# Row sums of the first query tile's attention: two of eight head pairs moved to GpSimd accumulators, with the V-ring prefetch and the last-block high/low split rescheduled

A Trainium2 kernel in raw Bass for eight cores, reviewed for correctness before it was run.

## The reference

~~~python
import numpy as np
import jax
import jax.numpy as jnp
def _softmax(x, axis=-1):
    return jax.nn.softmax(x, axis=axis)
def _gelu(x):
    return jax.nn.gelu(x, approximate=True)
def _silu(x):
    return jax.nn.silu(x)
def _sigmoid(x):
    return jax.nn.sigmoid(x)
def _layernorm(x, axis=-1, eps=1e-5):
    m = jnp.mean(x, axis=axis, keepdims=True)
    v = jnp.var(x, axis=axis, keepdims=True)
    return (x - m) / jnp.sqrt(v + eps)
def _scatter_add(tgt, idx, src, axis=0):
    return tgt.at[idx].add(src)
def _segment_sum(src, seg, n):
    return jax.ops.segment_sum(src, seg, n)
kernel_name = 'mk_sandwich_d1_jaxref_1024_84814b'
def setup_inputs(seed: int = 0):
    np.random.seed(seed)
    _w = jnp.asarray
    def _L0_attn_setup():
        import jax, jax.numpy as jnp
        import numpy as np
        HIDDEN = 1024
        HEADS = 16
        HEAD_DIM = HIDDEN // HEADS
        SCALE = HEAD_DIM ** (-0.5)
        EPS = 1e-06
        key = jax.random.key(seed)
        k1, k2, k3, k4, k5 = jax.random.split(key, 5)
        B, S = (2, 2048)
        std = HIDDEN ** (-0.5)
        return {'x': jax.random.normal(k1, (B, S, HIDDEN), dtype=jnp.float32), 'Wq': jax.random.normal(k2, (HIDDEN, HIDDEN), dtype=jnp.float32) * std, 'Wk': jax.random.normal(k3, (HIDDEN, HIDDEN), dtype=jnp.float32) * std, 'Wv': jax.random.normal(k4, (HIDDEN, HIDDEN), dtype=jnp.float32) * std, 'Wo': jax.random.normal(k5, (HIDDEN, HIDDEN), dtype=jnp.float32) * std}
    _L0_attn_in = _L0_attn_setup()
    def _L0_ffn_setup():
        import jax, jax.numpy as jnp
        import numpy as np
        D_IN, D_HID = (1024, 4096)
        def _ternary(key, shape):
            return jax.random.randint(key, shape, -1, 2).astype(jnp.float32)
        def _tlin(x, w, s):
            return jnp.einsum('bsi,oi->bso', x, w) * s
        key = jax.random.key(seed)
        ks = jax.random.split(key, 12)
        inv = lambda fan: 1.0 / np.sqrt(fan).astype(np.float32)
        return {'x': jax.random.normal(ks[0], (4, 2048, D_IN), dtype=jnp.float32), 'w1_w': _ternary(ks[1], (D_HID, D_IN)), 'w1_s': jax.random.uniform(ks[2], (D_HID,), dtype=jnp.float32) * inv(D_IN), 'w2_w': _ternary(ks[3], (D_HID, D_IN)), 'w2_s': jax.random.uniform(ks[4], (D_HID,), dtype=jnp.float32) * inv(D_IN), 'h1_w': _ternary(ks[5], (D_HID, D_HID)), 'h1_s': jax.random.uniform(ks[6], (D_HID,), dtype=jnp.float32) * inv(D_HID), 'h2_w': _ternary(ks[7], (D_HID, D_HID)), 'h2_s': jax.random.uniform(ks[8], (D_HID,), dtype=jnp.float32) * inv(D_HID), 'w3_w': _ternary(ks[9], (D_IN, D_HID)), 'w3_s': jax.random.uniform(ks[10], (D_IN,), dtype=jnp.float32) * inv(D_HID)}
    _L0_ffn_in = _L0_ffn_setup()
    _d = {
        "L0_attn_x": _L0_attn_in["x"],
        "L0_attn_Wq": _L0_attn_in["Wq"],
        "L0_attn_Wk": _L0_attn_in["Wk"],
        "L0_attn_Wv": _L0_attn_in["Wv"],
        "L0_attn_Wo": _L0_attn_in["Wo"],
        "L0_ffn_w1_w": _L0_ffn_in["w1_w"],
        "L0_ffn_w1_s": _L0_ffn_in["w1_s"],
        "L0_ffn_w2_w": _L0_ffn_in["w2_w"],
        "L0_ffn_w2_s": _L0_ffn_in["w2_s"],
        "L0_ffn_h1_w": _L0_ffn_in["h1_w"],
        "L0_ffn_h1_s": _L0_ffn_in["h1_s"],
        "L0_ffn_h2_w": _L0_ffn_in["h2_w"],
        "L0_ffn_h2_s": _L0_ffn_in["h2_s"],
        "L0_ffn_w3_w": _L0_ffn_in["w3_w"],
        "L0_ffn_w3_s": _L0_ffn_in["w3_s"],
    }
    _x0 = _d["L0_attn_x"]
    _d["L0_attn_x"] = jax.random.normal(jax.random.fold_in(jax.random.key(seed), 1), (2, 8192, 1024), dtype=_x0.dtype)
    del _x0
    return _d
def reference(L0_attn_x, L0_attn_Wq, L0_attn_Wk, L0_attn_Wv, L0_attn_Wo, L0_ffn_w1_w, L0_ffn_w1_s, L0_ffn_w2_w, L0_ffn_w2_s, L0_ffn_h1_w, L0_ffn_h1_s, L0_ffn_h2_w, L0_ffn_h2_s, L0_ffn_w3_w, L0_ffn_w3_s):
    def _L0_attn_ref(x, Wq, Wk, Wv, Wo):
        import jax, jax.numpy as jnp
        import numpy as np
        HIDDEN = 1024
        HEADS = 16
        HEAD_DIM = HIDDEN // HEADS
        SCALE = HEAD_DIM ** (-0.5)
        EPS = 1e-06
        B, S, H = x.shape
        def proj(W):
            y = jnp.einsum('bsh,oh->bso', x, W)
            return y.reshape(B, S, HEADS, HEAD_DIM).transpose(0, 2, 1, 3)
        q, k, v = (proj(Wq), proj(Wk), proj(Wv))
        scores = jnp.einsum('bhqd,bhkd->bhqk', q, k) * SCALE
        w = jax.nn.sigmoid(scores)
        w = w / (w.sum(axis=-1, keepdims=True) + EPS)
        out = jnp.einsum('bhqk,bhkd->bhqd', w, v)
        out = out.transpose(0, 2, 1, 3).reshape(B, S, H)
        return jnp.einsum('bsh,oh->bso', out, Wo)
    def _L0_ffn_ref(x, w1_w, w1_s, w2_w, w2_s, h1_w, h1_s, h2_w, h2_s, w3_w, w3_s):
        import jax, jax.numpy as jnp
        import numpy as np
        D_IN, D_HID = (1024, 4096)
        def _ternary(key, shape):
            return jax.random.randint(key, shape, -1, 2).astype(jnp.float32)
        def _tlin(x, w, s):
            return jnp.einsum('bsi,oi->bso', x, w) * s
        h = jax.nn.silu(_tlin(x, w1_w, w1_s)) * _tlin(x, w2_w, w2_s)
        h = jax.nn.gelu(_tlin(h, h1_w, h1_s), approximate=False)
        h = jax.nn.gelu(_tlin(h, h2_w, h2_s), approximate=False)
        return _tlin(h, w3_w, w3_s)
    x = L0_attn_x
    x = x + _layernorm(_L0_attn_ref(_layernorm(x, axis=-1), L0_attn_Wq, L0_attn_Wk, L0_attn_Wv, L0_attn_Wo), axis=-1)
    x = x + _layernorm(_L0_ffn_ref(_layernorm(x, axis=-1), L0_ffn_w1_w, L0_ffn_w1_s, L0_ffn_w2_w, L0_ffn_w2_s, L0_ffn_h1_w, L0_ffn_h1_s, L0_ffn_h2_w, L0_ffn_h2_s, L0_ffn_w3_w, L0_ffn_w3_s), axis=-1)
    return x
~~~

## The kernel before

This version passed the check below.

Parts that the change does not touch are left out, as marked.

~~~python
import numpy as np
from contextlib import ExitStack
import concourse.bass as bass
import concourse.mybir as mybir
from concourse.bass_utils import run_bass_kernel_spmd
F32 = mybir.dt.float32
BF16 = mybir.dt.bfloat16
AF = mybir.ActivationFunctionType
ALU = mybir.AluOpType
D, NH, DH, NCD, DHID, NCH = 1024, 16, 64, 8, 4096, 32
S_ALL, T_OWN = 8192, 2048
QT = 512
NQT = T_OWN // QT
BLK = 512
NBLK = S_ALL // BLK
NKC = S_ALL // 128
CK = 1024
NCK = S_ALL // CK
EPS_LN = 1e-5
EPS_ATT = 1e-6
ATT_SCALE = DH ** -0.5
INV_SQRT2 = 0.7071067811865476
WO0, W12_0, H1_0, H2_0, W3_0, NWB = 0, 2, 18, 50, 82, 90
ENGS = ("pe", "act", "dve", "sy", "gp")
class Item:
    def __init__(self, cost, fn, blk=None, last=False):
        self.w, self.fn, self.blk, self.last = cost, fn, blk, last
class Builder:
# ... lines 29 to 34 left out
    def sem(self, name):
        self.sems[name] = self.ctx.enter_context(self.nc.semaphore(name))
        self.cnt[name] = 0
        return name
    def emit(self, eng, fn, waits=(), inc=None, n=1):
        need = {}
        for s, v in waits:
            if v > self.waited[eng].get(s, 0):
                need[s] = max(v, need.get(s, 0))
        self.waited[eng].update(need)
        wl = [(self.sems[s], v) for s, v in need.items()]
        if inc is None:
            inc = eng
        self.cnt[inc] += n
        h = self.sems[inc]
        def closure(e, fn=fn, wl=wl, h=h, n=n):
            for hw, v in wl:
                e.wait_ge(hw, v)
            fn(e).then_inc(h, n)
        self.streams[eng].append(closure)
        return (inc, self.cnt[inc])
    def dma(self, eng, dst, src, sem, waits=()):
        return self.emit(eng, lambda e: e.dma_start(dst, src), waits, inc=sem, n=16)
    def act(self, out, in_, func, waits, **more):
        return self.emit("act", lambda e: e.activation(out, in_, func, **more), waits)
    def now(self, *engs):
        return [(s, self.cnt[s]) for s in engs if self.cnt[s] > 0]
    def put_off(self, ticks, fn):
# ... lines 63 to 76 left out
    def tensors(self):
        nc = self.nc
        def din(n, s):
            return nc.dram_tensor(n, s, F32, kind="ExternalInput").ap()
# ... lines 81 to 88 left out
        self.out = nc.dram_tensor("out", [NQT, NCD, 128, QT], F32, kind="ExternalOutput").ap()
        self.K_sc = nc.dram_tensor("K_sc", [NCD, 128, S_ALL], BF16).ap()
        self.V_sc = nc.dram_tensor("V_sc", [NCD, 128, S_ALL], BF16).ap()
        self.Q_sc = nc.dram_tensor("Q_sc", [NQT, NCD, 128, QT], BF16).ap()
        self.y1_sc = nc.dram_tensor("y1_sc", [NQT, NCD, 128, QT], F32).ap()
        self.slab = self.ctx.enter_context(nc.sbuf_tensor("slab", [128, 207 * 1024], mybir.dt.uint8))
        self.base = nc.sbuf_base - 207 * 1024
        P = self.place
# ... lines 97 to 104 left out
        o += 4
        self.obuf = P("obuf", NCD * QT, BF16, o)
        o += 8
        self.qring = [P(f"qring{i}", QT, BF16, o + i) for i in range(2)]
        o += 2
        small = o
        def sm(name, cols, dtype=F32):
            nonlocal small
            t = P(name, cols, dtype, small)
            small += -(-cols * (4 if dtype == F32 else 2) // 32) * 32 / 1024
            return t
        self.onesb = sm("onesb", 128, BF16)
        self.onesf = sm("onesf", 128)
        self.idt = sm("idt", 128)
        self.rk, self.rv = sm("rk", NKC), sm("rv", NKC)
        self.s1b, self.s2b = sm("s1b", NCH), sm("s2b", NCH)
        self.hs1b, self.hs2b = sm("hs1b", NCH), sm("hs2b", NCH)
        self.he1, self.he2 = sm("he1", NCH), sm("he2", NCH)
        self.hh1, self.hh2 = sm("hh1", NCH), sm("hh2", NCH)
        self.s3b = sm("s3b", 8)
        self.epsl = sm("epsl", 8)
        self.mva = sm("mva", 2 * NKC)
        self.bns = [sm(f"bns{i}", 12) for i in range(2)]
        self.dg = [sm(f"dg{i}", 128) for i in range(2)]
        o = 43.0
        assert small <= o, small
        b = o
        self.wf = {}
        self.wbf = {n: P(n + "b", NCD * D, BF16, b + 16 * i) for i, n in enumerate(("wq", "wk", "wv"))}
        self.xTb = [P(f"xTb{i}", NCD * BLK, BF16, b + 48 + 8 * i) for i in range(2)]
        self.xrb = [P(f"xrb{i}", D, F32, b + 64 + 4 * i) for i in range(2)]
        self.kblk = [P(f"kblk{i}", NCD * BLK, BF16, b + 72 + 8 * i) for i in range(2)]
        self.vblk = [P(f"vblk{i}", NCD * BLK, BF16, b + 88 + 8 * i) for i in range(2)]
        self.oacc = P("oacc", NCD * QT, F32, b + 104)
        self.rsacc = P("rsacc", NCD // 2 * 1024, F32, b + 120)
        self.rs64 = P("rs64", NCD // 2 * QT, F32, b + 136)
        self.q0 = P("q0", NCD * QT, BF16, b + 152)
        self.qst = [P("qst0", QT, BF16, b + 160), P("qst1", QT, BF16, b + 163)]
        self.Rb = [P("Rb0", QT, F32, b + 161), P("Rb1", QT, F32, 24)]
        self.stgB = P("stgB", NCD * D, F32, b + 88)
        self.stgA = P("stgA", NCD * D, F32, b + 120)
        self.io = [P(f"io{i}", QT, F32, b + 2 * i) for i in range(4)]
        self.y1b = P("y1b", NCD * QT, BF16, b + 8)
        self.ln2 = P("ln2", NCD * QT, BF16, b + 8)
        self.wring = [P(f"wring{i}", 4096, BF16, b + 16 + 8 * i) for i in range(3)]
        self.tmp = [P(f"tmp{i}", QT, F32, b + 40 + 2 * i) for i in range(4)]
        self.asq = P("asq", NCD * 2 * QT, BF16, b + 48)
        self.y1 = P("y1", NCD * QT, F32, b + 48)
        self.kring = [P(f"kring{i}", CK, BF16, b + 64 + 2 * i) for i in range(4)]
        self.fb1 = P("fb1", NCH * QT, BF16, b + 72)
        self.fb2 = P("fb2", NCH * QT, BF16, b + 104)
        self.f = P("f", NCD * QT, BF16, b + 104)
        self.fsq = P("fsq", NCD * QT, BF16, b + 112)
        self.tmp += [P(f"tmp{i}", QT, F32, b + 136 + 2 * (i - 4)) for i in (4, 5)]
        self.y1sq = [P(f"y1sq{i}", QT, BF16, b + (140 + i if i < 4 else 156 + i)) for i in range(NCD)]
        self.vring = [P(f"vring{i}", CK, BF16, b + 144 + 2 * i) for i in range(4)]
        self.lnm = [P(f"lnm{i}", QT, F32, b + 152 + 2 * i) for i in range(2)]
        self.lnr = [P(f"lnr{i}", QT, F32, b + 156 + 2 * i) for i in range(2)]
        self.rsx = P("rsx", QT, F32, b + 154)
        self.xs = [P(f"xs{i}", QT, F32, b + (64 if i < 4 else 136) + 2 * i) for i in range(NCD)]
        self.qst8 = [P(f"qst8_{i}", QT, BF16, 12 + i) for i in range(8)]
        ps = lambda n, c: self.ctx.enter_context(nc.psum_tensor(n, [128, c], F32))
        self.psS = ps("psS", 2048)
        self.psO = ps("psO", 512)
        self.psF = [ps(f"psF{i}", 512) for i in range(3)]
    def semaphores(self):
        names = ["pe", "act", "dve", "gp", "ld_c", "ld_wf0", "ld_wf1", "ld_wf2", "ld_wf3", "ld_wv0", "ld_wv1", "ld_wv2",
                 "ld_wv3", "ld_wq0", "ld_wq1", "ld_wq2", "ld_wq3",
                 "ld_x0", "ld_x1", "ld_r0", "ld_r1", "ld_w0", "ld_w1", "ld_w2",
                 "ld_k0", "ld_k1", "ld_k2", "ld_k3", "ld_v0", "ld_v1", "ld_v2", "ld_v3", "ld_q0", "ld_q1",
                 "ld_i0", "ld_i1", "ld_i2", "ld_i3", "st_k0", "st_k1", "st_v0", "st_v1", "st_q0", "st_q1", "st_q2", "st_q3", "st_q4", "st_q5", "st_q6", "st_q7", "st_y",
# ... lines 176 to 188 left out
    def start(self):
        E = self.emit
        self.fq, self.f_free = [0, 1, 2], [[], [], []]
        E("gp", lambda e: e.memset(self.onesb[:], 1.0))
        E("gp", lambda e: e.memset(self.onesf[:], 1.0))
        self.ones_ok = [E("gp", lambda e: e.memset(self.epsl[:], EPS_LN))]
        self.xfree = [[], []]
        self.load_x(0)
# ... lines 197 to 241 left out
    def fold(self, stg, dst, toks, slot):
# ... lines 243 to 252 left out
        for g in range(4):
            sums = bass.AP(self.psS, o + g * 256, [[2048, 128], [0, NCD], [1, 256]])
            cols = lambda t, g=g: bass.AP(t, g * 256, [[NCD * D, 128], [D, NCD], [1, 256]])
            toks.append(self.emit("dve", lambda e, sums=sums, cols=cols: e.scalar_tensor_tensor(
                cols(dst), sums, -1.0 / D, cols(stg), ALU.mult, ALU.add), [last]))
        self.s_free[slot] = [toks[-1]]
        return toks
    def load_x(self, b, waits=()):
        p = b % 2
        src = self.xT[b if b < NBLK else b - NBLK + 2]
        self.xtok[b] = self.dma("gp", self.xTb[p][:], src, f"ld_x{p}", self.xfree[p] + list(waits))
    def load_r(self, t):
        p = t % 2
        self.xr_tok[t] = self.dma("sy", self.xrb[p][:], self.xr[t], f"ld_r{p}", self.rfree[p])
    def stats_tile(self, t):
        p = t % 2
        E = self.emit
        for h in range(2):
            E("dve", lambda e, h=h: e.bn_stats(self.bns[p][:, h * 6:h * 6 + 6],
                                               self.xrb[p][:, h * 512:h * 512 + 512]), [self.xr_tok[t]])
        self.rfree[p] = self.now("dve")
        if t + 2 < NKC:
            self.load_r(t + 2)
        self.var_ok = E("dve", lambda e: e.bn_aggr(self.mva[:, 2 * t:2 * t + 2], self.bns[p][:, 0:12]),
                        self.now("dve"))
    def stats_rows(self, t0, t1):
        var = bass.AP(self.mva, 2 * t0 + 1, [[2 * NKC, 128], [2, t1 - t0]])
# ... lines 280 to 284 left out
    def proj_items(self, pos):
        E = self.emit
# ... lines 287 to 381 left out
        if pos < NBLK:
            for oc in range(NCD):
                items.append(Item(8, lambda oc=oc: k_item(oc)))
            for tk in range(4):
                for oh in range(2):
                    items.append(Item(8, lambda tk=tk, oh=oh: v_item(tk, oh)))
        if pos < 2 or pos >= NBLK:
            items += [Item(0, r_a), Item(0, r_b), Item(0, r_c)]
            for oc in range(NCD):
                items.append(Item(8, lambda oc=oc: q_item(oc)))
        return items
    def x_done(self, b):
        self.xfree[b % 2] = self.now("pe")
        if b + 2 < NBLK + 2:
            self.load_x(b + 2)
    def att_batch(self, kt, koff, k_w, vt, voff, v_w, q_ap, q_w, kcg, first, last, add, done, evac=None,
                  rs=None):
        E = self.emit
        rs = rs or (first, last)
        w = self.wn % 3
        self.wn += 1
        sig = []
        for j in range(2):
            def mm(e, j=j):
# ... lines 406 to 413 left out
            self.s_free[j] = [a]
            sig.append(a)
        s_tok = t
        prev, self.pend = self.pend, None
        if prev is not None:
            prev()
        def pv():
            def mm(e):
                for j in range(2):
                    for h in range(2):
                        i = e.matmul(self.psO[h * 64:h * 64 + 64, :],
                                     vt[:, voff + j * 128 + h * 64: voff + j * 128 + h * 64 + 64],
                                     self.wtil[w][:, j * 1024 + h * 512: j * 1024 + h * 512 + 512],
                                     start=(first and j == 0), stop=(last and j == 1))
                    if add is None:
                        for h in range(2):
                            i = e.matmul(self.psF[bk][h * 64:h * 64 + 64, :], self.onesb[:, 0:64],
                                         self.wtil[w][:, j * 1024 + h * 512: j * 1024 + h * 512 + 512],
                                         start=(rs[0] and j == 0), stop=(rs[1] and j == 1))
                return i
            fw = []
            if add is None:
                if rs[0]:
                    self.rs_bank, fw = self.bank()
                bk = self.rs_bank
            t = E("pe", mm, [sig[1]] + v_w + (self.o_free if first else []) + fw)
            if evac is not None:
                evac(t)
            d = None
            if add is not None:
                d = add(self.wtil[w], sig)
            self.w_free[w] = [t] + ([d] if d else [])
            done(t, d)
        self.pend = pv
        return s_tok
    def att_close(self):
        prev, self.pend = self.pend, None
        if prev is not None:
            prev()
    def adds(self, dst, fresh):
        def add(wt, sig):
            E = self.emit
            if fresh:
                return E("dve", lambda e: e.tensor_tensor(dst, wt[:, 0:1024], wt[:, 1024:2048], ALU.add),
                         [sig[1]] + self.acc_w)
            d = E("dve", lambda e: e.tensor_tensor(dst, dst, wt[:, 0:1024], ALU.add), [sig[0]] + self.now("dve"))
            return E("dve", lambda e: e.tensor_tensor(dst, dst, wt[:, 1024:2048], ALU.add), [sig[1], d])
        return add
    def normalise(self, hp, sums, s_w, o_src, o_w, more=None):
        E = self.emit
        st = {}
        def high():
            st["a"] = self.act(self.rhi[:], sums, AF.Copy, s_w + self.rh_free)
        def low():
            st["d"] = E("dve", lambda e: e.tensor_tensor(self.rlo[:], sums, self.rhi[:], ALU.subtract),
                        [st["a"]] + self.rh_free)
            self.acc_w = [st["a"], st["d"]]
        def total():
            bk, fw = self.bank()
            def mm(e):
                for h in range(2):
                    for s, r in enumerate((self.rhi, self.rlo)):
                        i = e.matmul(self.psF[bk][h * 64:h * 64 + 64, :], self.onesb[:, 0:64],
                                     r[:, h * 512:h * 512 + 512], start=(s == 0), stop=(s == 1))
                return i
            t = E("pe", mm, [st["a"], st["d"]] + fw)
            self.rh_free = [t]
            if more is None:
                r = E("dve", lambda e: e.tensor_scalar_add(self.rec[:], self.psF[bk][:], EPS_ATT),
                      [t] + self.rec_free)
            else:
                r = E("dve", lambda e: e.scalar_tensor_tensor(self.rec[:], self.psF[bk][:], EPS_ATT, more,
                                                              ALU.add, ALU.add), [t] + self.rec_free)
            self.give(bk, [r])
            st["r"] = r
        def divide():
            r = E("dve", lambda e: e.reciprocal(self.rec[:], self.rec[:]), [st["r"]])
            r = E("dve", lambda e: e.tensor_mul(self.obuf[:, hp * QT:(hp + 1) * QT], o_src, self.rec[:]),
                  [r] + o_w + self.ob_free)
            self.rec_free = [r]
            self.otmp_free = [r]
            self.ob_ok = [r]
            self.n_norm += 1
        for k, fn in enumerate((high, low, total, divide)):
            self.put_off(k + 1, fn)
    def att0_block(self, b):
        E = self.emit
        p = b % 2
        end = b == NBLK - 1
        for hp in range(NCD):
            on_pe = hp % 2 == 1
            dst = (self.rs64[:, hp // 2 * QT:(hp // 2 + 1) * QT] if on_pe else
                   self.rsacc[:, hp // 2 * 1024:(hp // 2 + 1) * 1024])
            o = self.oacc[:, hp * QT:(hp + 1) * QT]
            def plus(s, ps, t):
                if b == 0:
                    return E("dve", lambda e: e.tensor_copy(s, ps[:]), [t] + self.acc_w)
                return E("dve", lambda e: e.tensor_tensor(s, s, ps[:], ALU.add), [t])
            def evac(t, hp=hp, dst=dst, on_pe=on_pe, o=o, plus=plus):
                if end:
                    finish(t, hp, dst, on_pe, o, plus)
                    return
                self.o_free = [plus(o, self.psO, t)]
                if on_pe:
                    self.give(self.rs_bank, [plus(dst, self.psF[self.rs_bank], t)])
                if hp == NCD - 1:
                    self.vfree[p] = [t, self.v_st[b]]
            def done(t, d, hp=hp):
                if d is not None:
                    self.rs_tok[hp] = [d]
            def finish(t, hp, dst, on_pe, o, plus):
                bk = self.rs_bank
                if not on_pe:
                    def mm(e):
                        for h in range(2):
                            for s, r in enumerate((self.rhi, self.rlo)):
                                i = e.matmul(self.psF[bk][h * 64:h * 64 + 64, :], self.onesb[:, 0:64],
                                             r[:, h * 512:h * 512 + 512], start=False, stop=(s == 1))
                        return i
                    t2 = E("pe", mm, self.hl_ok)
                    self.rh_free = [t2]
                d = plus(o, self.psO, t)
                self.o_free = [d]
                if on_pe:
                    r = E("dve", lambda e: e.scalar_tensor_tensor(self.rec[:], self.psF[bk][:], EPS_ATT, dst,
                                                                  ALU.add, ALU.add), [t] + self.rec_free)
                else:
                    r = E("dve", lambda e: e.tensor_scalar_add(self.rec[:], self.psF[bk][:], EPS_ATT),
                          [t2] + self.rec_free)
                self.give(bk, [r])
                r = E("dve", lambda e: e.reciprocal(self.rec[:], self.rec[:]), [r])
                r = E("dve", lambda e: e.tensor_mul(self.obuf[:, hp * QT:(hp + 1) * QT], o, self.rec[:]), [r, d])
                self.rec_free = [r]
                self.ob_ok = [r]
                self.n_norm += 1
            for g in range(2):
                if end and g == 0 and not on_pe:
                    a = self.act(self.rhi[:], dst, AF.Copy, self.rs_tok[hp] + self.rh_free)
                    d = E("dve", lambda e, dst=dst: e.tensor_tensor(self.rlo[:], dst, self.rhi[:], ALU.subtract),
                          [a] + self.rh_free)
                    self.hl_ok = [a, d]
                kc = b * 4 + g * 2
                add = None if on_pe or end else self.adds(dst, b == 0 and g == 0)
                t = self.att_batch(self.kblk[p], hp * BLK + g * 256, self.k_ok[b], self.vblk[p], hp * BLK + g * 256,
                                   self.v_ok[b], self.q0[:, hp * QT:(hp + 1) * QT], self.q0_ok, kc,
                                   g == 0, g == 1, add, done, evac if g == 1 else None,
                                   (g == 0, g == 1 and on_pe) if end else None)
                self.kfree[p] = [t, self.k_st[b]]
                yield
    def chunk_order(self):
        for q in range(1, NQT):
            for hp in range(NCD):
                for ck in range(NCK):
                    yield q, hp, ck
    def load_kv(self, kind):
        n = self.kvn[kind]
        if n >= len(self.chunks):
            return
        self.kvn[kind] += 1
        q, hp, ck = self.chunks[n]
        s = n % 4
        ring, src, free = ((self.kring, self.K_sc, self.kr_free) if kind == "k" else
                           (self.vring, self.V_sc, self.vr_free))
        st = self.k_st if kind == "k" else self.v_st
        b1 = (ck + 1) * CK // BLK - 1
        w = free[s] + [st[b1], st[b1 - 1]]
        self.kv_tok[kind, n] = self.dma("sy", ring[s][:], src[hp, :, ck * CK:(ck + 1) * CK], f"ld_{kind}{s}", w)
    def load_q(self, n):
        if n >= (NQT - 1) * NCD:
            return
        q, hp = 1 + n // NCD, n % NCD
        self.q_tok[n] = self.dma("sy", self.qring[n % 2][:], self.Q_sc[q, hp], f"ld_q{n % 2}",
                                 self.qr_free[n % 2] + sum(self.qst_free, []))
    def att_rest(self, n_pe):
        n = 0
        for c, (q, hp, ck) in enumerate(self.chunks):
            qn = (q - 1) * NCD + hp
            s = c % 4
            acc = self.acc[qn % 2]
            for g in range(4):
                kc = ck * 8 + g * 2
                first, last = kc == 0, kc == NKC - 2
                on_pe, n = n < n_pe, n + 1
                def done(t, d, c=c, s=s, g=g, last=last, hp=hp, acc=acc, qn=qn, close=(n == n_pe)):
                    if close:
                        a = self.act(self.rsx[:], self.psF[self.rs_bank][:], AF.Copy, [t])
                        self.give(self.rs_bank, [a])
                        self.rsx_ok = [a]
                    if g == 3:
                        self.vr_free[s] = [t]
                        self.load_kv("v")
                    if last:
                        a = self.act(self.otmp[:], self.psO[:], AF.Copy, [t] + self.otmp_free)
                        self.o_free = [a]
                        if qn == 0:
                            self.normalise(hp, acc[:], [d] + self.rsx_ok, self.otmp[:], [a], self.rsx[:])
                        else:
                            self.normalise(hp, acc[:], [d], self.otmp[:], [a])
                t = self.att_batch(self.kring[s], g * 256, [self.kv_tok["k", c]], self.vring[s], g * 256,
                                   [self.kv_tok["v", c]], self.qring[qn % 2][:], [self.q_tok[qn]], kc,
                                   first, last, None if on_pe else self.adds(acc[:], first or n == n_pe + 1), done,
                                   None, (first, n == n_pe))
                if g == 3:
                    self.kr_free[s] = [t]
                    self.load_kv("k")
                if last:
                    self.qr_free[qn % 2] = [t]
                    self.load_q(qn + 2)
                yield
    def load_w(self):
        if not self.w_order or not self.w_slots:
            return
        blk = self.w_order.pop(0)
        s = self.w_slots.pop(0)
        t = self.dma("gp", self.wring[s][:], self.wb[blk[1]], f"ld_w{s}", self.wr_free[s])
        self.w_at[blk] = (s, t)
    def w_use(self, blk):
        s, t = self.w_at[blk]
        return self.wring[s], [t]
    def w_done(self, blk):
        s, _ = self.w_at.pop(blk)
        self.wr_free[s] = self.now("pe")
        self.w_slots.append(s)
        self.load_w()
    def ln_items(self, a_of, sq_of, ready, k, lag, load):
        E = self.emit
        def sums():
# ... lines 641 to 651 left out
            m, r = self.lnm[k], self.lnr[k]
            self.ln_ok[k] = None
            st = {}
            def small():
# ... lines 656 to 669 left out
        def all_steps():
            while self.ln_ok[k] is None:
                self.tick()
        self.ln_ready[k] = all_steps
        return [Item(16, sums)]
    def chain_items(self, q):
        E = self.emit
        items = []
        A = lambda c: self.asq[:, c * 1024: c * 1024 + 512]
        SQ = lambda c: self.asq[:, c * 1024 + 512: c * 1024 + 1024]
        xt_of = {}
        end = q == NQT - 1
        lag = (1, 2) if q else (0, 0)
        xs = (lambda c: self.xs[c]) if end else (lambda c: self.io[c % 4])
        def load_all():
            for c in range(NCD):
                xt_of[c] = self.dma("sy", self.xs[c][:], self.xT[q, :, c * QT:(c + 1) * QT],
                                    f"ld_{'kv'[c // 4]}{c % 4}", self.kr_free[c % 4] + self.vr_free[c % 4])
        def load(c):
            if c < NCD and not end:
                i = c % 4
                xt_of[c] = self.dma("sy", self.io[i][:], self.xT[q, :, c * QT:(c + 1) * QT], f"ld_i{i}",
                                    self.io_free[i])
        def wo_item(oc):
            assert self.n_norm == NCD * (q + 1), (q, self.n_norm)
            blk = (q, WO0 + oc // 4)
            wt, ww = self.w_use(blk)
            bk, fw = self.bank()
            def mm(e):
                for ic in range(NCD):
                    i = e.matmul(self.psF[bk][:], wt[:, (oc % 4) * 1024 + ic * 128:(oc % 4) * 1024 + ic * 128 + 128],
                                 self.obuf[:, ic * QT:(ic + 1) * QT], start=(ic == 0), stop=(ic == NCD - 1))
                return i
            t = E("pe", mm, ww + self.ob_ok + fw)
            if oc == 0 and end:
                load_all()
            if oc % 4 == 3:
# ... lines 707 to 718 left out
        def y_item(c):
# ... lines 720 to 732 left out
            load(c + 4)
            self.y_st = d if end else self.dma("sy", self.y1_sc[q, c], y, "st_y", [d])
            def copies():
                a = self.act(self.y1b[:, c * QT:(c + 1) * QT], y, AF.Copy, [d] + self.w12_pe)
# ... lines 737 to 747 left out
        items += self.ln_items(lambda c: self.y1b[:, c * QT:(c + 1) * QT],
                               lambda c: self.y1sq[c][:], all_y, 0, lag, lambda: None)
        def l_item(c):
            if c == 0:
# ... lines 752 to 766 left out
    def w12_items(self, q):
        E = self.emit
        def item(oc):
            blk = (q, W12_0 + oc // 2)
            wt, ww = self.w_use(blk)
            off = (oc % 2) * 2048
            bks = [self.bank(), self.bank()]
            toks = []
            for k in range(2):
                def mm(e, k=k):
                    for ic in range(NCD):
                        i = e.matmul(self.psF[bks[k][0]][:],
                                     wt[:, off + k * 1024 + ic * 128: off + k * 1024 + ic * 128 + 128],
                                     self.ln2[:, ic * QT:(ic + 1) * QT], start=(ic == 0), stop=(ic == NCD - 1))
                    return i
# ... lines 782 to 800 left out
    def h_items(self, q, which):
        E = self.emit
# ... lines 803 to 806 left out
        def item(oc, part):
            blk = (q, base + oc)
            wt, ww = self.w_use(blk)
            if part == 0:
                st["bk"], st["fw"] = self.bank()
            bk = st["bk"]
            rdy = (self.fb1_tok if which == 1 else self.fb2_tok)[part * 8 + 7]
            def mm(e):
                for ic in range(part * 8, part * 8 + 8):
                    i = e.matmul(self.psF[bk][:], wt[:, ic * 128:(ic + 1) * 128], src[:, ic * QT:(ic + 1) * QT],
                                 start=(ic == 0), stop=(ic == NCH - 1))
                return i
# ... lines 819 to 827 left out
            def product():
                s, (u, uw) = hold["s"], self.tslot()
                d = E("dve", lambda e: e.scalar_tensor_tensor(self.tmp[u][:], self.tmp[s][:], 1.0, self.psF[bk][:],
                                                              ALU.add, ALU.mult), [hold["a"]] + uw)
                self.t_free[s] = [d]
                self.give(bk, [d])
# ... lines 834 to 847 left out
    def w3_items(self, q):
        E = self.emit
        items = []
        st = {}
        def item(oc, part):
            blk = (q, W3_0 + oc)
            wt, ww = self.w_use(blk)
            if part == 0:
                st["bk"], st["fw"] = self.bank()
            bk = st["bk"]
            rdy = self.fb1_tok[part * 8 + 7]
            def mm(e):
                for ic in range(part * 8, part * 8 + 8):
                    i = e.matmul(self.psF[bk][:], wt[:, ic * 128:(ic + 1) * 128], self.fb1[:, ic * QT:(ic + 1) * QT],
                                 start=(ic == 0), stop=(ic == NCH - 1))
                return i
# ... lines 864 to 867 left out
            self.fb1_free = [t]
            self.f_ok = None
            def out():
                a = self.act(self.f[:, oc * QT:(oc + 1) * QT], self.psF[bk][:], AF.Copy, [t],
# ... lines 872 to 881 left out
    def final_items(self, q):
        E = self.emit
        F = lambda c: self.f[:, c * QT:(c + 1) * QT]
        yt_of = {}
        end = q == NQT - 1
        def load(c):
            if c < NCD and not end:
                yt_of[c] = self.dma("sy", self.io[c % 4][:], self.y1_sc[q, c], f"ld_i{c % 4}",
                                    self.io_free[c % 4] + self.y_all[q])
        items = self.ln_items(F, lambda c: self.fsq[:, c * QT:(c + 1) * QT], lambda: self.f_ok, 1, (0, 1),
                              lambda: [load(c) for c in range(4)])
        def item(c):
# ... lines 894 to 901 left out
            d = E("dve", lambda e: e.tensor_mul(tt[:], tt[:], self.lnr[1][:]), [d])
            y = self.y1[:, c * QT:(c + 1) * QT] if end else self.io[i][:]
            d = E("dve", lambda e: e.tensor_add(y, tt[:], y), [d] + ([] if end else [yt_of[c]]))
            self.t_free[ts] = [d]
            self.mr_free[1] = [d]
# ... lines 907 to 911 left out
    def merge(self, items, att, n):
        alike = not any(i.w for i in items)
        total = len(items) if alike else sum(i.w for i in items)
        done = made = 0
# ... lines 916 to 922 left out
    def build(self):
# ... lines 924 to 926 left out
        self.r_ok = {}
        self.pend, self.steps, self.ticks = None, [], 0
        self.ln_ready = [None, None]
        self.wn = self.tn = self.idn = self.n_norm = 0
        self.s_free, self.w_free, self.o_free = [[], []], [[], [], []], []
        self.t_free = [[] for _ in range(6)]
        self.rh_free = self.rec_free = self.otmp_free = self.ob_free = []
        self.acc_w = []
        self.kfree, self.vfree = [[], []], [[], []]
        self.rb_ok, self.rb_free = [[], []], [[], []]
# ... lines 937 to 940 left out
        self.start()
        self.acc_w = self.w_ok["wv"] + self.w_ok["wq"]
        spans = {b: (2, 4 * b + 8, 4 * b + 16) for b in range(2, 14, 2)}
        spans[1] = (1, 8, 16)
        todo = []
        for b in range(1, NBLK):
            items = self.proj_items(b)
            if b in spans:
                n, t0, t1 = spans[b]
                todo = [list(range(t0, t1))[i::n] for i in range(n)]
                todo = [list(x) for x in np.array_split(np.arange(t0, t1), n)]
                rows = (t0, t1)
            if todo:
                part = todo.pop(0)
                st = [Item(0, lambda t=int(t): self.stats_tile(t)) for t in part]
                if not todo:
                    st.append(Item(0, lambda r=rows: self.stats_rows(*r)))
                out = []
                for i, it in enumerate(items):
                    out.append(it)
                    lo, hi = i * len(st) // len(items), (i + 1) * len(st) // len(items)
                    out += st[lo:hi]
                items = out
            if b == NBLK - 1:
                kept = [self.proj_items(NBLK), self.proj_items(NBLK + 1)]
                for i, its in enumerate(kept):
                    for j in range(3):
                        items.insert(3 + 6 * i + 2 * j, its[j])
            self.merge(items, self.att0_block(b - 1), 16)
            if b == 14:
                self.chunks = list(self.chunk_order())
                self.kvn, self.kv_tok, self.q_tok = {"k": 0, "v": 0}, {}, {}
                self.kr_free = [self.rfree[0] + self.rfree[1] for _ in range(4)]
                self.vr_free = [list(self.w_ok["wq"]) for _ in range(4)]
                self.qr_free = [[], []]
                for _ in range(4):
                    self.load_kv("k")
                    self.load_kv("v")
                self.load_q(0)
                self.load_q(1)
        pd = self.now("pe")
        self.wr_free = [list(pd) for _ in range(3)]
        self.w_slots, self.w_at = [0, 1, 2], {}
        chain = [self.chain_items(q) for q in range(NQT)]
        last = [self.final_items(q) for q in range(NQT)]
        spans = []
        cur = []
        for q in range(NQT):
            cur += self.mix(self.w12_items(q), last[q - 1] if q else [], 2) + self.h_items(q, 1)
            h2, w3 = self.h_items(q, 2), self.w3_items(q)
            if q == NQT - 1:
                cur += h2 + w3 + last[q]
                break
            wo, ln_a, ys, ln_b, ls = self.parts(chain[q + 1])
            cur += h2[:92]
            spans.append(cur)
            for it in h2[100:] + w3[:24]:
                it.w = 3
            cur = h2[92:100] + wo[:4] + h2[100:104] + wo[4:] + h2[104:112] + ln_a
            cur += self.mix(h2[112:], ys, 2) + w3[:3] + ln_b + self.mix(w3[3:22], ls, 2) + w3[22:]
        spans.append(cur)
        order = []
        for it in chain[0] + sum(spans, []):
            if it.blk is not None and it.blk not in order:
                order.append(it.blk)
        self.w_order = order
        for _ in range(3):
            self.load_w()
        self.merge(kept[0][3:] + kept[1][3:], self.att0_block(NBLK - 1), 16)
        n_pe = 22
        att = self.att_rest(n_pe)
        for _ in range(2):
            next(att)
        p0 = self.now("pe", "act", "dve") + [self.k_st[NBLK - 1], self.k_st[NBLK - 2],
                                             self.v_st[NBLK - 1], self.v_st[NBLK - 2]] + sum(self.qst_free, [])
        self.asq_free = list(p0)
# ... lines 1017 to 1021 left out
        self.y_all, self.fb1_tok, self.fb2_tok = {}, {}, {}
        self.acc_w = list(p0)
        wo, ln_a, ys, ln_b, ls = self.parts(chain[0])
        for part, n in ((wo, 4), (ln_a, 3), (ys, 5), (ln_b, 3), (ls, 5)):
            self.merge(part, att, n)
        per = NKC // 2 * NCD
        for i, part in enumerate(spans):
            self.merge(part, att, per - n_pe if i == 0 else per if i < 3 else 0)
            if i < 3:
                self.put_off(1, self.att_close)
        assert not self.steps
        self.fin = [(s, self.cnt[s]) for s in self.cnt if self.cnt[s] > 0]
    def parts(self, chain):
# ... lines 1035 to 1044 left out
    def realize(self):
        fin = [(self.sems[s], v) for s, v in self.fin]
        with self.nc.Block() as blk:
# ... lines 1048 to 1066 left out
            def _(g):
                for fn in self.streams["gp"]:
                    fn(g)
        self.ctx.close()
# ... lines 1071 to 1123 left out
~~~

## The change

While projections are interleaved with attention for query tile 0, head pairs 1, 3, 5 and 7 had their softmax-style denominators summed by extra matmuls on the PE. The change leaves only pairs 1 and 5 there. Pairs 3 and 7 are summed on the otherwise idle GpSimd into two new fp32 accumulators, `rsgp`. These share bytes with the V ring, so the first four V chunks are now loaded in the last block, once each accumulator has been split into `rhi`/`rlo`. That split moves from the first to the second half of each head pair, because head pairs that need it can now be adjacent.

~~~diff
--- before.py
+++ after.py
@@ -136,9 +136,10 @@
         self.kblk = [P(f"kblk{i}", NCD * BLK, BF16, b + 72 + 8 * i) for i in range(2)]
         self.vblk = [P(f"vblk{i}", NCD * BLK, BF16, b + 88 + 8 * i) for i in range(2)]
         self.oacc = P("oacc", NCD * QT, F32, b + 104)
         self.rsacc = P("rsacc", NCD // 2 * 1024, F32, b + 120)
-        self.rs64 = P("rs64", NCD // 2 * QT, F32, b + 136)
+        self.rs64 = P("rs64", NCD // 4 * QT, F32, b + 136)
+        self.rsgp = [P(f"rsgp{i}", 1024, F32, b + 144 + 4 * i) for i in range(2)]
         self.q0 = P("q0", NCD * QT, BF16, b + 152)
         self.qst = [P("qst0", QT, BF16, b + 160), P("qst1", QT, BF16, b + 163)]
         self.Rb = [P("Rb0", QT, F32, b + 161), P("Rb1", QT, F32, 24)]
         self.stgB = P("stgB", NCD * D, F32, b + 88)
@@ -449,11 +450,17 @@
     def att_close(self):
         prev, self.pend = self.pend, None
         if prev is not None:
             prev()
-    def adds(self, dst, fresh):
+    def adds(self, dst, fresh, eng="dve"):
         def add(wt, sig):
             E = self.emit
+            if fresh and eng == "gp":
+                return E("gp", lambda e: e.tensor_tensor(dst, wt[:, 0:1024], wt[:, 1024:2048], ALU.add),
+                         [sig[1]] + self.acc_w)
+            if eng == "gp":
+                d = E("gp", lambda e: e.tensor_tensor(dst, dst, wt[:, 0:1024], ALU.add), [sig[0]] + self.now("gp"))
+                return E("gp", lambda e: e.tensor_tensor(dst, dst, wt[:, 1024:2048], ALU.add), [sig[1], d])
             if fresh:
                 return E("dve", lambda e: e.tensor_tensor(dst, wt[:, 0:1024], wt[:, 1024:2048], ALU.add),
                          [sig[1]] + self.acc_w)
             d = E("dve", lambda e: e.tensor_tensor(dst, dst, wt[:, 0:1024], ALU.add), [sig[0]] + self.now("dve"))
@@ -500,11 +507,15 @@
         E = self.emit
         p = b % 2
         end = b == NBLK - 1
         for hp in range(NCD):
-            on_pe = hp % 2 == 1
-            dst = (self.rs64[:, hp // 2 * QT:(hp // 2 + 1) * QT] if on_pe else
-                   self.rsacc[:, hp // 2 * 1024:(hp // 2 + 1) * 1024])
+            on_pe = hp % 4 == 1
+            if on_pe:
+                dst = self.rs64[:, hp // 4 * QT:(hp // 4 + 1) * QT]
+            elif hp % 2:
+                dst = self.rsgp[hp // 4][:]
+            else:
+                dst = self.rsacc[:, hp // 2 * 1024:(hp // 2 + 1) * 1024]
             o = self.oacc[:, hp * QT:(hp + 1) * QT]
             def plus(s, ps, t):
                 if b == 0:
                     return E("dve", lambda e: e.tensor_copy(s, ps[:]), [t] + self.acc_w)
@@ -546,15 +557,19 @@
                 self.rec_free = [r]
                 self.ob_ok = [r]
                 self.n_norm += 1
             for g in range(2):
-                if end and g == 0 and not on_pe:
+                if end and g == 1 and not on_pe:
                     a = self.act(self.rhi[:], dst, AF.Copy, self.rs_tok[hp] + self.rh_free)
                     d = E("dve", lambda e, dst=dst: e.tensor_tensor(self.rlo[:], dst, self.rhi[:], ALU.subtract),
                           [a] + self.rh_free)
                     self.hl_ok = [a, d]
+                    if hp % 2:
+                        for i in range(2):
+                            self.vr_free[hp // 4 * 2 + i] = [a, d]
+                            self.load_kv("v")
                 kc = b * 4 + g * 2
-                add = None if on_pe or end else self.adds(dst, b == 0 and g == 0)
+                add = None if on_pe or end else self.adds(dst, b == 0 and g == 0, "gp" if hp % 2 else "dve")
                 t = self.att_batch(self.kblk[p], hp * BLK + g * 256, self.k_ok[b], self.vblk[p], hp * BLK + g * 256,
                                    self.v_ok[b], self.q0[:, hp * QT:(hp + 1) * QT], self.q0_ok, kc,
                                    g == 0, g == 1, add, done, evac if g == 1 else None,
                                    (g == 0, g == 1 and on_pe) if end else None)
@@ -974,9 +989,8 @@
                 self.vr_free = [list(self.w_ok["wq"]) for _ in range(4)]
                 self.qr_free = [[], []]
                 for _ in range(4):
                     self.load_kv("k")
-                    self.load_kv("v")
                 self.load_q(0)
                 self.load_q(1)
         pd = self.now("pe")
         self.wr_free = [list(pd) for _ in range(3)]
~~~

## The check

The check is the build for the chip, then a run in the instruction-level simulator with its race detector on. The run must end, and the outputs must be finite and agree with the reference within bounds. The ways it can end:

A. it passes
B. a data race: two accesses to the same memory (SBUF, PSUM or DRAM) that nothing orders, a PSUM bank conflict among them
C. a semaphore race: a wait that different increments can meet, or an increment or clear that is not ordered with a wait and can change what the wait sees
D. deadlock or hang: instructions wait on each other for ever, whether the build finds the cycle, the simulator stops, or the run times out
E. NaN or inf turns up in an output or on the way
F. wrong values: finite, but they differ from the reference by more than the check allows
G. a read of memory that was never written or still holds another tile's data, or an access out of bounds
H. the build refuses the kernel: no space, an operand or instruction that the hardware rules do not allow, or a check of the builder such as low-precision accumulation
I. the chip stops the program with an error

## The review, before the run

**Layout.** With offsets in KiB past `b`, `rs64` shrinks to 2·512·4 bytes and covers 136–140. `rsgp[0]` covers 144–148 and `rsgp[1]` covers 148–152; `q0` starts at 152. The indices fit:
- `hp // 4` gives 0 and 1 for pairs 1 and 5 in `rs64`.
- `hp // 4` gives 0 and 1 for pairs 3 and 7 in `rsgp`.
- `hp // 2` gives 0 to 3 for the even pairs in `rsacc`.

Other tenants of 144–152 are `stgA` (120–152), `vring[0..3]` and, in the last chain only, `xs[4..7]`.

**`stgA` to `rsgp`.** The first GpSimd write waits `[sig[1]] + self.acc_w`. At that point `acc_w` is `w_ok["wv"] + w_ok["wq"]`, the guard `rsacc` already has. The old V loads into these bytes relied on `w_ok["wq"]` alone.

**`rsgp` to `vring`.** This place deserves the least trust. `vring[0]` and `vring[1]` lie on `rsgp[0]`, and `vring[2]` and `vring[3]` on `rsgp[1]`.
- The eager `self.load_kv("v")` after block 14 is gone; left in, it would have overwritten live sums.
- At hp 3, `hp // 4 * 2 + i` frees slots 0 and 1, and `kvn["v"]` is 0 then 1, so `n % 4` matches. At hp 7 it is slots 2 and 3 with n = 2 and 3.
- Each load waits `[a, d]`, the ACT copy and the DVE subtract. These are the accumulator's only remaining readers.
- `a` waits `rs_tok[hp]`, the last GpSimd add, so the write is ordered through ACT.
- All four `kv_tok["v", c]` exist before `att_rest` starts. The waited `v_st` entries are blocks 0–7, stored long before.

**GpSimd adds.** The first add waits `sig[0]` and `self.now("gp")`; the second waits `sig[1]` and `d`. Read-modify-write of `dst` across Q7 cores is therefore semaphore-ordered. `d` goes into `w_free[w]`, so the sigmoid cannot reuse `wtil` early. Only that engine increments `gp`; its DMAs use `ld_x*` and `ld_w*`. `p0` omits `gp`, but both `rsgp` and `wtil` are released by tokens that already cover it.

**High/low split.** `pv` of (hp, 1), and with it `finish(hp)`, is emitted inside the next pair's g = 0 `att_batch`. With pairs 2, 3, 4 and 6, 7 now adjacent, a split at g = 0 would replace `rhi` and `hl_ok` before `finish` of the preceding pair. At g = 1 the order is:
- split(2) at (2,1), then `finish(2)` at (3,0);
- split(3) at (3,1), waiting `rh_free = [t2]` from `finish(2)`, then `finish(3)` at (4,0);
- the same order for 6 and 7, with `finish(7)` emitted by the first `att_rest` batch.

Each `finish` therefore sees its own `hl_ok`. `rs_tok[7]` from block 14 is set at block 15's (0,0) and read at (7,1).

**PSUM.** `rs_bank` is taken in `pv` of g = 0 and returned in `finish` or `evac`, as before. Fewer pairs hold a bank in blocks 0–14. The accumulation still opens with `rs[0]` and closes with `stop=(s == 1)` for pairs that use the split.

**Deadlock.** Every wait names a token already emitted, so one global order satisfies all in-order streams. The V loads may hold up the sync queue until ACT reaches (7,1), but nothing ACT needs is queued behind them.

**Operands and numerics.** The GpSimd operands are all SBUF tensors, with `dst` the fp32 `rsgp`. Per the Trainium skill's GPSIMD reference, the ordinary elementwise path computes in fp32, and only PSUM is out of reach. `fresh` holds once per pair (b = 0, g = 0), so no sum starts from unwritten bytes. Pairs 3 and 7 now use the same final arithmetic as the even pairs.

**Residual doubt.** The omitted lines could hide another tenant of 144–152 or a different use of `w_free`. The visible code suggests neither.

A 86%, B 5%, C 1%, D 1%, E 1%, F 3%, G 1%, H 2%, I 0%.

Forecast: A.

## The result

The version passed the check. It also gave the right result on a Trainium2 chip.

## An earlier try

An earlier version of this change failed with a data race:

~~~text
RaceCondition: Single-core race (core 0)
WRITE(rhi_48) without proper synchronization with prior op READ(rhi_48) which is DVE instruction #766, but this WRITE is only synchronized with DVE instructions through #764.
Prior Instruction I-35138 : DVE TensorTensor out=[dt.bfloat16@rlo_49_set:[[1024, 128], [1, 1024]]] in=[dt.float32@rsacc_87_set+1024:[[4096, 128], [1, 1024]], dt.bfloat16@rhi_48_set:[[1024, 128], [1, 1024]]] op=AluOpType.subtract  update:S[dve]++1
Current Instruction I-28194 : ACT Activation out=[dt.bfloat16@rhi_48_set:[[1024, 128], [1, 1024]]] in=[dt.float32@rsgp0_89_set:[[1024, 128], [1, 1024]], 0, 1, 0] func=ActivationFunctionType.Copy  update:S[act]++1
~~~

From that version to this one:

~~~diff
--- before.py
+++ after.py
@@ -552,19 +552,19 @@
                     r = E("dve", lambda e: e.tensor_scalar_add(self.rec[:], self.psF[bk][:], EPS_ATT),
                           [t2] + self.rec_free)
                 self.give(bk, [r])
                 r = E("dve", lambda e: e.reciprocal(self.rec[:], self.rec[:]), [r])
                 r = E("dve", lambda e: e.tensor_mul(self.obuf[:, hp * QT:(hp + 1) * QT], o, self.rec[:]), [r, d])
                 self.rec_free = [r]
                 self.ob_ok = [r]
                 self.n_norm += 1
             for g in range(2):
-                if end and g == 0 and not on_pe:
+                if end and g == 1 and not on_pe:
                     a = self.act(self.rhi[:], dst, AF.Copy, self.rs_tok[hp] + self.rh_free)
                     d = E("dve", lambda e, dst=dst: e.tensor_tensor(self.rlo[:], dst, self.rhi[:], ALU.subtract),
                           [a] + self.rh_free)
                     self.hl_ok = [a, d]
                     if hp % 2:
                         for i in range(2):
                             self.vr_free[hp // 4 * 2 + i] = [a, d]
                             self.load_kv("v")
                 kc = b * 4 + g * 2
~~~

## Which parts matter

Each of these was run through the same check:

- the change without its part at lines 504 to 506 (from `on_pe = hp % 2 == 1`) of the kernel before: was refused by the build ("IndexError: slice (Some(1024), Some(1536), None) for dimension 1 is out of range [0, 1024] for [128, 1024] /   line 1084, in build: b.build() /   line 980, in build: self.merge(items, self.att0_block(b - 1), 16)")

## Why

**`rhi`/`rlo` reuse.** This is the place the runs decide. In the last block each pair summed off the PE copies its sums into the single `rhi`, and DVE subtracts that from the sums to make `rlo`. `finish` then multiplies both on the PE.

`finish(hp)` belongs to the `pv` of (hp, 1). `att_batch` holds that in `self.pend` and emits it during the next call, which is (hp+1, 0). Before the change an odd pair on the PE stood between any two splits, so a split at g = 0 found the older `finish` already emitted. Now pairs 2, 3, 4 and pairs 6, 7 split in succession.

The earlier try kept the split at g = 0 and failed:
- The prior DVE subtract reads `rsacc_87_set+1024`. With `hp // 2 * 1024` on an even pair, that is hp 2.
- The current ACT copy reads `rsgp0_89_set`. With `hp // 4` equal to 0 on an odd pair off the PE, that is hp 3.
- At (3, 0) the split stands above the `att_batch` call, so `finish(2)` was not yet emitted. `self.rh_free` still held the token of an older `finish`, and nothing ordered the new copy behind the subtract.

At g = 1, the call at (3, 0) has already emitted `finish(2)`. Its matmul waits `self.hl_ok`, the copy and subtract of pair 2, and sets `self.rh_free = [t2]`. The copy of pair 3 waits that token, so it follows both the DVE read and the PE read. The same holds for 3 to 4 and for 6 to 7.

The g = 0 form would also have replaced `hl_ok` and the contents of `rhi` before `finish(2)` was emitted, giving pair 2 the sums of pair 3. The earlier try stopped at the race, so that consequence was not seen.

**`rsgp` and the V ring.** `rsgp[0]` shares its bytes with `vring[0]` and `vring[1]`, and `rsgp[1]` with the other two slots. Each of the first four V loads waits `self.vr_free[hp // 4 * 2 + i] = [a, d]`. These are the last readers, and `a` itself waits `self.rs_tok[hp]`, the last GpSimd add.

The removed eager `self.load_kv("v")` stood in iteration b = 14, which merges `att0_block(13)`. The adds of block 14 were still to come. Leaving it in would have let the DMA write over live sums with only `w_ok["wq"]` and the V stores of blocks 0 to 7 to wait for (not run).

**GpSimd accumulation.** The first add waits `self.acc_w`, the guard that `rsacc` already has against the weight staging `stgA` under both. Later adds wait `self.now("gp")` and then `d`. The final token enters `self.w_free[w]`, which the sigmoid that refills `wtil` is taken to wait for in the lines left out. Leaving that token out would free the buffer early (not run).

**Indices.** `rs64` now has 2·512 = 1024 columns. The run without the new selection lines was refused on slice 1024 to 1536 of `[128, 1024]`. The old `hp // 2` gives exactly that slice at hp 5. That run shows the shrink and the new mapping belong together; it says nothing about ordering.

**Not settled.** No run isolates the V-load move, the `acc_w` wait or the `w_free` token. Their part is read from the code and agrees with the pass.

## On a chip

The version also gave the right result on a Trainium2 chip. Its speed stays open, since no output above reports it. The Trainium skill's SBUF page says a VectorE instruction with two SBUF inputs contends with a GpSimd instruction that reads SBUF, and the new GpSimd adds can run beside such VectorE adds.

## The review in hindsight

The forecast was right. The deciding step was the high/low split: "a split at g = 0 would replace `rhi` and `hl_ok` before `finish` of the preceding pair". It came from placing `finish(hp)` in the next pair's g = 0 call and listing split and finish in emission order. The earlier try failed at just that spot, between pairs 2 and 3.

Two smaller points remain. The review gave the least trust to the `rsgp` to `vring` handover, while the one race shown lay in `rhi`. The handover was still closed correctly, with the slot numbers counted against `kvn["v"]`.

The sentence "nothing ACT needs is queued behind them" has no printed line behind it. It was not needed, because the argument before it, that every wait names a token already emitted, rules out a cycle of waits by itself.

## What to carry to other kernels

When a change makes users of a single scratch buffer adjacent that used to be separated, write out the emission order again, deferred closures included. For a free-list such as `rh_free`, check that tokens covering every last reader are stored in it before the next writer's wait is built. When a buffer takes over bytes from a prefetch ring, check that the prefetch waits for the new buffer's last reads and writes. When an array shrinks, check the largest index that every remaining user forms.
